# A change to a kernel

A Trainium2 kernel in Tile. Each change is traced through the code before it is run; then its result is given, and at the end why.

## The inputs

From the reference program:

~~~python
kernel_name = 'mk_gnn_resnorm_d1_gnn_r8_db2771'
_drawn_inputs = setup_inputs
def setup_inputs(seed: int=0):
    np.random.seed(seed)
    _w = jnp.asarray
    def _rec_inputs():
        import jax
        import jax.numpy as jnp
        _gk = jax.random.key(seed)
        x = -0.000202 + 1 * jax.random.normal(jax.random.fold_in(_gk, 1), (6250, 128), jnp.float32)
        _s = jax.random.randint(jax.random.fold_in(_gk, 2), (100000,), 0, 6250, jnp.int32)
        _d = jax.random.randint(jax.random.fold_in(_gk, 3), (100000,), 0, 6250, jnp.int32)
        _loop = jnp.arange(6250, dtype=jnp.int32)
        src = jnp.concatenate([_s, _d, _loop])
        dst = jnp.concatenate([_d, _s, _loop])
        _o = jnp.argsort(dst, stable=True)
        src = src[_o]
        dst = dst[_o]
        edge_attr_128 = -6.47781e-05 + 0.999943 * jax.random.normal(jax.random.fold_in(_gk, 11), (206250, 128), jnp.float32)
        return (x, src, dst, edge_attr_128)
    x, src, dst, edge_attr_128 = _rec_inputs()
    def _L0_gnn_setup():
        import jax, jax.numpy as jnp
        import numpy as np
        N_NODES = 6250
        N_EDGES = 200000
        DIM_H = 128
        N_HEADS = 8
        OUT_DIM = DIM_H // N_HEADS
        key = jax.random.key(seed)
        ks = jax.random.split(key, 7)
        scale = 1.0 / np.sqrt(DIM_H)
        return {'h': jax.random.normal(ks[0], (N_NODES, DIM_H), dtype=jnp.float32), 'edge_attr': jax.random.normal(ks[1], (N_EDGES, DIM_H), dtype=jnp.float32), 'WQ': jax.random.normal(ks[2], (DIM_H, DIM_H), dtype=jnp.float32) * scale, 'WK': jax.random.normal(ks[3], (DIM_H, DIM_H), dtype=jnp.float32) * scale, 'WV': jax.random.normal(ks[4], (DIM_H, DIM_H), dtype=jnp.float32) * scale, 'WE': jax.random.normal(ks[5], (DIM_H, DIM_H), dtype=jnp.float32) * scale, 'edge_index': jax.random.randint(ks[6], (2, N_EDGES), 0, N_NODES, dtype=jnp.int64)}
    _L0_gnn_all = _L0_gnn_setup()
    _L0_gnn_in = {k: v for k, v in _L0_gnn_all.items() if k in ('WQ', 'WK', 'WV', 'WE')}
    del _L0_gnn_all
    return {'x': x, 'src': src, 'dst': dst, 'edge_attr_128': edge_attr_128, 'L0_gnn_WQ': _L0_gnn_in['WQ'], 'L0_gnn_WK': _L0_gnn_in['WK'], 'L0_gnn_WV': _L0_gnn_in['WV'], 'L0_gnn_WE': _L0_gnn_in['WE']}
def setup_inputs(seed=0):
    import zlib
    import numpy as np
    out = dict(_drawn_inputs(seed))
    spreads = {}
    factors = {}
    for name, (base, spread) in spreads.items():
        noise = np.random.default_rng([zlib.crc32(name.encode()), seed]).standard_normal(out[name].shape)
        drawn = base * np.exp(spread * noise) if base else spread * noise
        out[name] = jnp.asarray(drawn.astype(out[name].dtype))
    for name, factor in factors.items():
        out[name] = (out[name] * factor).astype(out[name].dtype)
    return out
~~~

## The kernel

This version passes the check below.

~~~python
from contextlib import ExitStack
import concourse.bass as bass
import concourse.tile as tile
from concourse import mybir
from concourse.bass import ds
from concourse._compat import with_exitstack
F32 = mybir.dt.float32
I32 = mybir.dt.int32
BF16 = mybir.dt.bfloat16
U8 = mybir.dt.uint8
AF = mybir.ActivationFunctionType
ALU = mybir.AluOpType
AX = mybir.AxisListType
P = 128
N, E, D, H, DH = 6250, 206250, 128, 8, 16
NT = (E + P - 1) // P
EPAD = NT * P
B = 4
G = 4
HW = 64
HALF = 16
DRIFT = 24
LEFT, RIGHT = 1, 1
XC = LEFT + N + RIGHT
MW = D + H
CH = 8
GB = 13
XB = 12
LOCK = XB + 6
STEP = 3
GLEAD = 2
OHB = 3
TAIL = 8
NX = 7
LAST = NT - TAIL
QL = N // P
HEAD = 132
NG = (NT + G - 1) // G
AHEAD = 2
EB = 6
SLAG = 2
WT = 8
RC = 16
NJ = (NT + WT - 1) // WT
QW = 42
QP = 3
QROWS = QP * QW
QLOOK = 3
QREG = 16
COL0 = 26
COLP = (11, 6)
COLN = 8
COL2 = 8
COLV = 56
COLL = 8
READS = 2
RING = 4096
SUMS = 8
XT_AT = RING + P
NB = (N + P - 1) // P
def cut_batches():
    out, t = [], 0
    while t < NT:
        k = B
        if t >= NT - TAIL:
            k = 2 if NT - t > 3 else 1
        out.append(range(t, t + k))
        t += k
    return out
def column_tiles():
    batches = cut_batches()
    at = (COL0 + k * COLP[0] // COLP[1] for k in range(len(batches)))
    return [batches[b][-1] for b in at if b < len(batches) and batches[b][-1] < NT - TAIL - 4 * B]
def pair_of(t):
    return (t // (2 * G), t // G % 2) if t < LAST else (NT, 1)
def pair_start(k):
    return (2 * k * G * N + NT // 2) // NT - DRIFT
def window_start(t):
    k, half = pair_of(t)
    return QL * P + HW if k == NT else pair_start(k) + HALF * half
def q_built(j):
    return min(NB, (j * N // NJ + 3 * P - 1) // P)
@with_exitstack
def edge_attention(ctx: ExitStack, tc: tile.TileContext, x, xT, srcT, srcC, dstT, dstB, dst0, bnd, loB, onB, eaT,
                   wq, wkv, we, out, kv, qtab, qs, relD, relO):
    nc = tc.nc
    cp = ctx.enter_context(tc.tile_pool(name="const", bufs=1))
    xz = cp.tile([P, XC, 2], F32, name="xz")
    xT_sb = xz[:, :, 0]
    C0 = min(NT, HEAD)
    src_sb = [cp.tile([P, C0], I32, name="src0"), cp.tile([P, max(1, NT - C0)], I32, name="src1")]
    nc.sync.dma_start(src_sb[0], srcT[:, :C0])
    wkv_sb = cp.tile([D, 2 * D], F32, name="wkv_sb")
    nc.scalar.dma_start(wkv_sb, wkv)
    wq_sb = cp.tile([D, D], F32, name="wq_sb")
    we_sb = cp.tile([D, D], F32, name="we_sb")
    nc.scalar.dma_start(we_sb, we)
    nc.scalar.dma_start(wq_sb, wq)
    steps5 = cp.tile([P, HW], BF16, name="steps5")
    nc.sync.dma_start(steps5, onB)
    ones = cp.tile([P, 1], F32, name="ones")
    nc.vector.memset(ones, 1.0)
    iota_f = cp.tile([P, P], F32, name="iota_f")
    shift = cp.tile([P, 3 * P], F32, name="shift")
    ident = cp.tile([P, P], F32, name="ident")
    onehots = [cp.tile([P, 2, B, P], F32, name=f"onehot{i}") for i in range(OHB)]
    cnt_i = cp.tile([1, 1], I32, name="cnt_i")
    batches = cut_batches()
    nbat = len(batches)
    col_batches = [t // B for t in column_tiles()]
    col_half = (len(col_batches) + 1) // 2
    col_at = cp.tile([col_half, 2, P], I32, name="col_at")
    def src_col(t):
        return src_sb[0][:, t:t + 1] if t < C0 else src_sb[1][:, t - C0:t - C0 + 1]
    with ExitStack() as fast:
        ip = fast.enter_context(tc.tile_pool(name="init", bufs=1))
        ep = fast.enter_context(tc.tile_pool(name="edges", bufs=EB))
        cuts = [XC * i // NX for i in range(NX + 1)]
        for i, (a, b) in enumerate(zip(cuts, cuts[1:])):
            st = ep.tile([P, CH * P], F32, name="ea")
            nc.sync.dma_start(st[:, :b - a], xT[:, a:b])
            if i % 2:
                nc.vector.tensor_copy(xT_sb[:, a:b], st[:, :b - a])
            else:
                nc.scalar.copy(xT_sb[:, a:b], st[:, :b - a])
        lo_sb = ip.tile([P, 2, 2], I32, name="lo_sb")
        nc.scalar.dma_start(lo_sb, loB.rearrange("(g p) h -> p g h", p=P))
        io_i = ip.tile([P, 3 * P], I32, name="io_i")
        nc.gpsimd.iota(io_i, pattern=[[1, 3 * P]], base=-P, channel_multiplier=-1)
        io2 = ip.tile([P, P], I32, name="io2")
        nc.gpsimd.iota(io2, pattern=[[1, P]], base=0, channel_multiplier=0)
        nc.vector.tensor_scalar(shift[:HW], io_i[:HW], 0, None, op0=ALU.is_equal)
        nc.vector.tensor_scalar(shift[HW:], io_i[HW:], HALF - HW, None, op0=ALU.is_equal)
        nc.vector.tensor_scalar(ident, io_i[:, P:2 * P], 0, None, op0=ALU.is_equal)
        for h in range(2):
            for tl in onehots:
                nc.vector.memset(tl[:, h, :, HW - HW * h:P - HW * h], 0.0)
        nc.vector.tensor_copy(iota_f, io2)
        dB_sb = [ip.tile([P, WT * P], I32, name="dB_sb", bufs=1)]
        nc.scalar.dma_start(dB_sb[0][:min(P, NJ)], dstB[:min(P, NJ)])
        bnd_c = ip.tile([P, (NJ + P - 1) // P], I32, name="bnd_c")
        nc.scalar.dma_start(bnd_c, bnd[1:].rearrange("o (g p) -> p (o g)", p=P))
        starts = ip.tile([1, NJ], I32, name="starts")
        nc.scalar.dma_start(starts, dst0)
        bnd_r = ip.tile([1, NJ], I32, name="bnd_r")
        nc.scalar.dma_start(bnd_r, bnd[:1, :NJ])
        nc.vector.tensor_tensor(starts, starts, bnd_r, op=ALU.min)
        nc.vector.tensor_scalar(starts, starts, QP, None, op0=ALU.mult)
        third = ip.tile([P, 1], I32, name="third")
        nc.gpsimd.iota(third, pattern=[[0, 1]], base=0, channel_multiplier=21846)
        nc.vector.tensor_scalar(third, third, 16, None, op0=ALU.arith_shift_right)
        node = ip.tile([P, 1], F32, name="node")
        nc.vector.tensor_copy(node, third)
        cn = ip.tile([P, 16], F32, name="cn")
        nc.vector.memset(cn, 0.0)
        counts = []
        def count(rows, cl, vals, hi):
            nc.vector.tensor_scalar(cl, vals, 0.0, float(hi), op0=ALU.max, op1=ALU.min)
            nc.vector.tensor_tensor(cl, cl, vals, op=ALU.is_equal)
            nc.vector.tensor_reduce(cn[:rows, len(counts):len(counts) + 1], cl, axis=AX.X, op=ALU.add)
            counts.append(rows)
        counted = []
        def from_window(i):
            a, k = i * P, min(P, NJ - i * P)
            if i == len(dB_sb):
                dB_sb.append(ip.tile([P, WT * P], I32, name="dB_sb", bufs=1))
                nc.sync.dma_start(dB_sb[i][:k], dstB[a:a + k])
            d = dB_sb[i]
            w = ip.tile([P, 1], F32, name="wq0", bufs=2)
            nc.vector.tensor_tensor(w[:k], d[:k, :1], bnd_c[:k, i:i + 1], op=ALU.min)
            r = ip.tile([P, WT * P], BF16, name="relq", bufs=1)
            nc.vector.tensor_scalar(r[:k], d[:k], w[:k], None, op0=ALU.subtract)
            nc.sync.dma_start(relD[a:a + k], r[:k])
            cl = ep.tile([P, CH * P], F32, name="ea")
            u = ip.tile([P, 2, WT * P], BF16, name="relo", bufs=1)
            nc.vector.tensor_tensor(u[:k, 0].rearrange("p (h e) -> p h e", h=2),
                                    d[:k].rearrange("p (h e) -> p h e", h=2),
                                    lo_sb[:k, i, :, None].to_broadcast([k, 2, WT * P // 2]), op=ALU.subtract)
            nc.sync.dma_start(relO[0, a:a + k], u[:k, 0])
            nc.vector.tensor_tensor(cl[:k], u[:k, 0], u[:k, 0], op=ALU.mult)
            v = ip.tile([P, WT * P], BF16, name="relv", bufs=1)
            nc.scalar.copy(u[:k, 1], cl[:k])
            nc.sync.dma_start(relO[1, a:a + k], u[:k, 1])
            nc.vector.tensor_tensor(v[:k], cl[:k], u[:k, 1], op=ALU.subtract)
            nc.sync.dma_start(relO[2, a:a + k], v[:k])
            counted.append((k, u, r))
        def count_window():
            k, u, r = counted.pop(0)
            cl = ep.tile([P, CH * P], F32, name="ea")
            count(k, cl[:k], r[:k], QW - 1)
            count(k, cl[:k], u[:k, 0], HW - 1)
        def late_loads():
            if NT > C0:
                nc.sync.dma_start(src_sb[1], srcT[:, C0:])
        def count_inside():
            nc.vector.tensor_reduce(cn[:, :1], cn, axis=AX.X, op=ALU.add)
            pc = psT.tile([1, 1], F32, name="pc", tag="oT")
            nc.tensor.matmul(pc, cn[:, :1], ones, start=True, stop=True)
            nc.vector.tensor_copy(cnt_i, pc)
        gp = fast.enter_context(tc.tile_pool(name="gather", bufs=GB))
        wp = fast.enter_context(tc.tile_pool(name="work", bufs=3))
        sp = fast.enter_context(tc.tile_pool(name="sums", bufs=7))
        psE = fast.enter_context(tc.tile_pool(name="psE", bufs=1, space=bass.MemoryType.PSUM))
        psQ = fast.enter_context(tc.tile_pool(name="psQ", bufs=1, space=bass.MemoryType.PSUM))
        psT = fast.enter_context(tc.tile_pool(name="psT", bufs=2, space=bass.MemoryType.PSUM))
        psA = fast.enter_context(tc.tile_pool(name="psA", bufs=2, space=bass.MemoryType.PSUM))
        psX = fast.enter_context(tc.tile_pool(name="psX", bufs=1, space=bass.MemoryType.PSUM))
        psO = fast.enter_context(tc.tile_pool(name="psO", bufs=1, space=bass.MemoryType.PSUM))
        rows5 = [cp.tile([P, WT * P], BF16, name=f"rows5{i}") for i in range(3)]
        for tl in rows5:
            nc.vector.memset(tl, 1.0)
        exp_p = psX.tile([P, B, H], F32, name="exp_p")
        def pair_bank(i, name, shape):
            pool, tag = ((psE, "eps"), (psT, "oT"), (psQ, "qps"), (psT, "oT"))[i % 4]
            return pool.tile(shape, F32, name=name, tag=tag)
        KB = 4
        def table(b0):
            st = ep.tile([P, CH * P], F32, name="ea").rearrange("p (k f) -> p k f", k=KB)
            blocks = range(b0, min(NB, b0 + KB))
            for b in blocks:
                n = min(P, N - b * P)
                ps = pair_bank(b, "kvacc", [P, 2 * D])
                made = nc.tensor.matmul(ps[:n], xT_sb[:, LEFT + b * P:LEFT + b * P + n], wkv_sb,
                                        start=True, stop=True)
                if b % 2:
                    nc.vector.tensor_copy(st[:n, b - b0, :], ps[:n])
                else:
                    nc.scalar.copy(st[:n, b - b0, :], ps[:n])
            full = [b for b in blocks if (b + 1) * P <= N]
            if full:
                nc.sync.dma_start(
                    kv[b0 * P:(b0 + len(full)) * P].rearrange("(b p) f -> p b f", p=P),
                    st[:, :len(full), :])
            if len(full) < len(blocks):
                b = blocks[-1]
                nc.sync.dma_start(kv[b * P:N], st[:N - b * P, b - b0, :])
            return made
        manual = []
        xbs, stores, norms, pending, ready, finished, loaded_x = {}, [], [], [], [], [], set()
        built, qwork, loaded, regs, rels = [], [], {}, [], {}
        def q_rows(q):
            n = min(P, N - q * P)
            ps = psT.tile([P, D], F32, name="qrows", tag="oT")
            nc.tensor.matmul(ps[:n], xT_sb[:, LEFT + q * P:LEFT + q * P + n], wq_sb, start=True, stop=True)
            yield ps
            st = wp.tile([P, QP, D], BF16, name="qst", bufs=2)
            r1 = wp.tile([P, D], F32, name="qr1", bufs=2)
            yield nc.vector.tensor_copy(st[:n, 0, :], ps[:n])
            yield nc.vector.tensor_tensor(r1[:n], ps[:n], st[:n, 0, :], op=ALU.subtract)
            yield nc.vector.tensor_copy(st[:n, 1, :], r1[:n])
            yield nc.vector.tensor_tensor(st[:n, 2, :], r1[:n], st[:n, 1, :], op=ALU.subtract)
            nc.sync.dma_start(qs[q * P * QP:(q * P + n) * QP].rearrange("(p s) f -> p s f", s=QP), st[:n])
            built.append(q)
        def build_q(until, now):
            while qwork or (now and len(built) < until):
                if not qwork:
                    qwork.append(q_rows(len(built)))
                if next(qwork[0], None) is None:
                    qwork.pop()
                if not now:
                    break
        def load_q(j):
            if j >= NJ or j in loaded:
                return
            if j % QREG == 0:
                regs[:] = nc.values_load_multi_w_load_instructions(
                    starts[0:1, j:min(NJ, j + QREG)], engines=(mybir.EngineType.SP,),
                    min_val=0, max_val=(N - QW) * QP,
                    skip_runtime_bounds_check_because="starts are bounded by bnd")[1]
            loaded[j] = wp.tile([QROWS, D], BF16, name="qw", bufs=QLOOK + 2)
            nc.sync.dma_start(loaded[j], qs[ds(regs[j % QREG], QROWS), :])
        def load_rel(c):
            if c in rels or c * RC >= NT:
                return
            n = min(RC, NT - c * RC) * P
            rels[c] = wp.tile([QROWS, RC * P], BF16, name="relb", bufs=2)
            nc.sync.dma_start(rels[c][:, :n], relD.rearrange("j e -> (j e)")[None, c * RC * P:c * RC * P + n]
                              .to_broadcast([QROWS, n]))
        chunks, aggs, sums, st8, expanded = {}, {}, {}, {}, {}
        ohs, ohTs = {}, {}
        def load_chunk(c):
            if c in chunks or c * CH >= NT:
                return
            n = min(CH, NT - c * CH) * P
            tl = ep.tile([P, CH * P], F32, name="ea")
            nc.sync.dma_start(tl[:, :n], eaT[:, c * CH * P:c * CH * P + n])
            chunks[c] = tl
        def ea_tiles(t, n):
            load_chunk(t // CH)
            j = t % CH * P
            return chunks[t // CH][:, j:j + n * P]
        def lag(b):
            return max(STEP, 12 - (b - LOCK) // 16)
        col_tiles, xz_bytes = {}, xz.rearrange("p n z -> p (n z)").bitcast(U8)
        used = [0]
        copied, projected = [0, 0], []
        mid = P - COLV
        few, pairs2 = -(-mid // COLN), COLV // COL2
        cut = [mid * i // few for i in range(few + 1)] + [mid + COL2 * (i + 1) for i in range(pairs2)]
        pieces = list(zip(cut, cut[1:]))
        kinds = [pieces[:few], pieces[few:]]
        ahead, read = [[], []], [0, 0]
        def addresses(v):
            while len(ahead[v]) < 1 + READS and read[v] < len(col_batches) * len(kinds[v]):
                k, j = divmod(read[v], len(kinds[v]))
                read[v] += 1
                i, j = kinds[v][j]
                ahead[v].append(nc.values_load_multi_w_load_instructions(
                    col_at[k % col_half:k % col_half + 1, k // col_half, i:j],
                    engines=((mybir.EngineType.Activation, mybir.EngineType.DVE)[v],),
                    min_val=XT_AT + 8 * LEFT - 4, max_val=XT_AT + 8 * (LEFT + N - 1),
                    skip_runtime_bounds_check_because="edges name nodes")[1])
        def columns(b, v, part=1.0):
            mine = kinds[v]
            due = int((b + part - 1 - COL0 + COLL) * len(mine) * COLP[1] / COLP[0] + 1e-6)
            while copied[v] < min(due, len(col_batches) * len(mine)):
                k, j = divmod(copied[v], len(mine))
                addresses(v)
                at = ahead[v].pop(0)
                copied[v] += 1
                if k not in col_tiles:
                    col_tiles[k] = wp.tile([P, P], F32, name="xcol", bufs=6)
                to, (i, e) = col_tiles[k].bitcast(U8), mine[j]
                if v:
                    for c in range(0, e - i, 2):
                        nc.vector.tensor_tensor(to[:, 4 * (i + c):4 * (i + c) + 8], xz_bytes[:, ds(at[c] - XT_AT, 8)],
                                                xz_bytes[:, ds(at[c + 1] - XT_AT, 8)], op=ALU.bitwise_or)
                else:
                    for c in range(e - i):
                        nc.scalar.copy(to[:, 4 * (i + c):4 * (i + c) + 4], xz_bytes[:, ds(at[c] - XT_AT, 4)])
        def project_columns(b):
            if b not in col_batches:
                return
            g = gathered[b]
            k = col_batches.index(b)
            pk = psT.tile([P, 2 * D], F32, name="colkv", tag="oT")
            nc.tensor.matmul(pk, col_tiles.pop(k), wkv_sb, start=True, stop=True)
            projected.append((g, pk))
        def place_columns():
            while projected:
                g, pk = projected.pop()
                nc.scalar.copy(g[:, B - 1, :], pk)
        def gather(b, made=None):
            rows, f = (x, D) if b < XB else (kv, 2 * D)
            g = gp.tile([P, B, 2 * D], F32, name="kvrows")
            for i, t in enumerate(batches[b]):
                if b in col_batches and i == B - 1:
                    continue
                k = min(P, (E - t * P + 63) // 64 * 64)
                if k < P:
                    nc.vector.memset(g[k:, i, :], 0.0)
                ins = nc.gpsimd.indirect_dma_start(
                    out=g[:k, i, :f], out_offset=None, in_=rows,
                    in_offset=bass.IndirectOffsetOnAxis(ap=src_col(t)[:k], axis=0))
                if i == 0 and b >= LOCK:
                    made = expanded[b - lag(b)]
                if i == 0 and made is not None:
                    tc.add_manual_dep(ins.ins, made.ins.name,
                                      mybir.DependencyInfo(mybir.DependencyClass.Sync, mybir.DependencyReason.DATA),
                                      reason="gathers keep to TensorE's pace")
            return g
        def project(g, n):
            pt = psT.tile([P, B, P], F32, name="xtps", tag="oT")
            for i in range(n):
                nc.tensor.transpose(pt[:, i, :], g[:, i, :D], ident)
            xgT = wp.tile([P, B, P], F32, name="xgT", tag="kq", bufs=2)
            nc.scalar.copy(xgT[:, :n], pt[:, :n])
            for i in range(0, n, 2):
                k = min(2, n - i)
                pk = pair_bank(i // 2, "kvps", [P, 2, 2 * D])
                for j in range(k):
                    nc.tensor.matmul(pk[:, j, :], xgT[:, i + j, :], wkv_sb, start=True, stop=True)
                nc.scalar.copy(g[:, i:i + k, :], pk[:, :k, :])
        def pairs(b):
            return 2 if b % 2 == 0 and b + 1 < nbat and batches[b + 1][-1] < LAST else 1
        def load_rows(c):
            if c < NJ:
                nc.sync.dma_start(rows5[c % 3][:3], relO[:, c])
        marks = {}
        def stage_0(b):
            if b in ohs:
                return
            t0, n, k = batches[b][0], len(batches[b]), pairs(b)
            m = psO.tile([P, 2 * B, HW], F32, name="marks")
            for i in range(n if k == 1 else 2 * B):
                e0 = (t0 + i) % WT * P
                nc.tensor.matmul(m[:, i, :], rows5[(t0 + i) // WT % 3][:, e0:e0 + P], steps5, start=True, stop=True)
            oh = onehots[used[0] % OHB]
            used[0] += 1
            h = pair_of(t0)[1]
            for i in range(k):
                ohs[b + i] = oh[:, h + i]
            marks[b] = m, oh, h, n, k
        def mark(b):
            if b not in marks:
                return
            m, oh, h, n, k = marks.pop(b)
            base = oh[:, h, :n, HW * h:HW * h + HW]
            if k == 2:
                (p_, *dims) = [list(x) for x in base.ap]
                base = bass.AP(tensor=base.tensor, offset=base.offset, ap=[p_, [B * P + HW, 2], *dims])
                m = m.rearrange("p (k b) w -> p k b w", k=2)
            else:
                m = m[:, :n]
            nc.scalar.activation(base, m, AF.Relu)
        def stage_0t(b):
            if b in ohTs:
                return
            t0, n, k = batches[b][0], len(batches[b]), pairs(b)
            ohT = wp.tile([QROWS, 2 * B * P], BF16, name="onehotT", bufs=3)
            e0 = t0 % RC * P
            w = n * P if k == 1 else 2 * B * P
            nc.vector.tensor_scalar(ohT[:, :w], rels[t0 // RC][:, e0:e0 + w], node[:QROWS], None,
                                    op0=ALU.is_equal)
            for i in range(k):
                ohTs[b + i] = ohT[:, i * B * P:i * B * P + n * P]
        def stage_a(b, g):
            t0, n = batches[b][0], len(batches[b])
            if b < XB:
                project(g, n)
            ohT = ohTs.pop(b)
            pq = psQ.tile([P, B, D], F32, name="qps")
            for i in range(n):
                expanded[b] = nc.tensor.matmul(pq[:, i, :], ohT[:, i * P:i * P + P], loaded[t0 // WT],
                                               start=True, stop=True)
            pe = psE.tile([P, B, D], F32, name="eps")
            ea = ea_tiles(t0, n)
            for i in range(n):
                nc.tensor.matmul(pe[:, i, :], ea[:, i * P:i * P + P], we_sb, start=True, stop=True)
            st8[b] = [n, g, pq, pe]
        def stage_b(b):
            n, g, pq, pe = st8[b]
            t0 = wp.tile([P, B, D], F32, name="kq", bufs=2)
            nc.vector.tensor_tensor(t0[:, :n], g[:, :n, :D], pq[:, :n], op=ALU.mult)
            yield
            nc.vector.tensor_tensor(t0[:, :n], t0[:, :n], pe[:, :n], op=ALU.mult)
            yield
            sc = wp.tile([P, B, H], F32, name="sc")
            nc.vector.tensor_reduce(sc[:, :n], t0[:, :n].rearrange("p b (h d) -> p b h d", h=H),
                                    axis=AX.X, op=ALU.add)
            yield
            nc.vector.tensor_scalar(sc[:, :n], sc[:, :n], -20.0, 20.0, op0=ALU.max, op1=ALU.min)
            st8[b] = [n, g, sc]
        def weigh(b):
            n, g, sc = st8[b]
            nc.scalar.activation(exp_p[:, :n], sc[:, :n], AF.Exp, scale=0.25)
            m = wp.tile([P, B, MW], F32, name="msg")
            nc.scalar.activation(m[:, :n, D:], sc[:, :n], AF.Exp, scale=0.25)
            st8[b] = [n, g, m]
        def windows(q):
            return [(k, pair_start(k) - q * P) for k in range(min(NT, LAST + 2 * G - 1) // (2 * G))
                    if -HW - HALF < pair_start(k) - q * P < P]
        def add_windows(ps, q, first, stop):
            parts = windows(q)
            for i, (k, s) in enumerate(parts):
                nc.tensor.matmul(ps, shift[:, P - s:2 * P - s], sums[k // 2][:, k % 2],
                                 start=first and i == 0, stop=stop and i == len(parts) - 1)
        fins = {}
        def finish(q):
            ps = psT.tile([P, MW], F32, name="finps", tag="oT")
            add_windows(ps, q, True, True)
            if q % 2 == 0:
                fins[q] = sp.tile([P, 2, MW], F32, name="fin", bufs=2)
            fin = fins[q - q % 2]
            nc.scalar.copy(fin[:, q % 2], ps)
            if q % 2:
                q -= 1
                pending.append(layernorm(nc, sp, fins.pop(q), xbs.pop(q), out, q, 2, stores))
        def messages(b):
            n, g, m = st8[b]
            nc.vector.tensor_tensor(
                m[:, :n, :D].rearrange("p b (h d) -> p b h d", h=H),
                g[:, :n, D:].rearrange("p b (h d) -> p b h d", h=H),
                exp_p[:, :n, :, None].to_broadcast([P, n, H, DH]), op=ALU.mult)
        def stage_c(b):
            (n, g, m), oh = st8.pop(b), ohs.pop(b)
            for i in range(n):
                t = batches[b][i]
                k, half = pair_of(t)
                q = t * N // NT // P
                if q % 2 == 0 and q < NB and q not in loaded_x:
                    loaded_x.add(q)
                    xbs[q] = load_x(nc, sp, x, q, min(2, NB - q))
                final = k == NT
                u = k if final else k // 2
                first = u not in aggs
                if first:
                    aggs[u] = psA.tile([P, 2, MW], F32, name="agg")
                    if final:
                        add_windows(aggs[u][:, 0], QL, True, False)
                tail = k == NT if t == NT - 1 else pair_of(t + 1)[0] != k
                nc.tensor.matmul(aggs[u][:, 0 if final else k % 2], oh[:, i, :], m[:, i, :],
                                 start=not final and t % (2 * G) == 0, stop=tail)
                if tail and final:
                    norms.extend(pending)
                    pending.clear()
                    while norms:
                        fill()
                    norms.append(layernorm(nc, sp, aggs.pop(u)[:, :1], xbs.pop(QL), out, QL, 1, stores))
                elif tail and (k % 2 == 1 or t == LAST - 1):
                    sums[u] = sp.tile([P, 2, MW], F32, name="sum", bufs=SUMS)
                    nc.scalar.copy(sums[u][:, :k % 2 + 1], aggs.pop(u)[:, :k % 2 + 1])
                    while len(finished) < QL and all(v // 2 <= u for v, _ in windows(len(finished))):
                        ready.append(len(finished))
                        finished.append(u)
        gathered = {b: gather(b) for b in range(2)}
        for b0 in range(0, NB, KB):
            made = table(b0)
            if b0 < 4 * KB:
                a = XC * b0 // (4 * KB)
                nc.vector.memset(xz[:, a:XC * (b0 + KB) // (4 * KB), 1], 0.0)
            if b0 == 2 * KB:
                load_chunk(0)
            for b in range(len(gathered), min(XB, nbat)):
                if (b - 2 if b < 5 else b) * KB > b0:
                    break
                gathered[b] = gather(b, made=made)
        assert len(gathered) == min(XB, nbat)
        from_window(0)
        build_q(q_built(QLOOK + 2), True)
        nc.sync.dma_start(col_at, srcC.rearrange("(h p) e -> p h e", h=2))
        nc.vector.tensor_scalar(col_at, col_at, 8, XT_AT + 8 * LEFT, op0=ALU.mult, op1=ALU.add)
        odd = col_at[:, :, mid:].rearrange("k h (c z) -> k h c z", z=2)[:, :, :, 1]
        nc.vector.tensor_scalar(odd, odd, 4, None, op0=ALU.subtract)
        load_rel(0)
        load_rows(0)
        load_rows(1)
        for j in range(QLOOK):
            load_q(j)
        def fill(rows=True):
            if qwork and rows:
                build_q(0, False)
            elif norms and next(norms[0], None) is None:
                norms.pop(0)
        held = []
        for b in range(nbat + 3):
            if b >= XB and not manual:
                manual.append(fast.enter_context(tc.manual_schedule()))
            held += [(b + SLAG, store) for store in stores]
            stores.clear()
            if held and (held[0][0] <= b or b >= nbat):
                held.pop(0)[1]()
            if b < nbat:
                load_chunk(batches[b][0] // CH + EB - 3)
                load_rel(batches[b][0] // RC + 1)
                if batches[b][0] % WT == 0:
                    load_rows(batches[b][0] // WT + 2)
                load_q(batches[b][0] // WT + QLOOK)
                g = gathered.pop(b)
                if b == min(XB, nbat - 1):
                    late_loads()
                if b == 14:
                    from_window(1)
                if b == 12:
                    count_window()
                if b == 24:
                    count_window()
                if b == 0:
                    stage_0t(0)
                stage_a(b, g)
                stage_0(b)
                if b + GLEAD < nbat and b + GLEAD not in gathered:
                    gathered[b + GLEAD] = gather(b + GLEAD)
            norms.extend(pending)
            pending.clear()
            for _ in range(len(ready) if b >= nbat - 2 else 1):
                if ready:
                    finish(ready.pop(0))
            steps = stage_b(b - 1) if 0 <= b - 1 < nbat else iter(())
            next(steps, None)
            if b + 1 < nbat:
                stage_0t(b + 1)
            if b < nbat and b % 2 == 0:
                columns(b, 1, 0.3)
            fill(False)
            next(steps, None)
            if b < nbat:
                columns(b, 1, 0.55)
            fill()
            next(steps, None)
            if b < nbat:
                columns(b, 1, 0.8)
            fill()
            if b < nbat:
                columns(b, 1)
            fill()
            next(steps, None)
            if 0 <= b - 2 < nbat:
                messages(b - 2)
            if 0 <= b - 1 < nbat:
                weigh(b - 1)
            if b < nbat:
                mark(b)
            place_columns()
            if b < nbat:
                columns(b, 0)
            if 0 <= b - 2 < nbat:
                stage_c(b - 2)
            if b < nbat:
                project_columns(b + GLEAD)
                build_q(q_built(min(NJ - 1, batches[b][0] // WT + QLOOK + 2)), True)
                if not qwork and len(built) < q_built(
                        min(NJ - 1, batches[min(nbat - 1, b + 3)][0] // WT + QLOOK + 2)):
                    qwork.append(q_rows(len(built)))
                    next(qwork[0])
            if b == min(60, nbat):
                count_inside()
            if b == min(80, nbat + 1):
                inside = nc.values_load(cnt_i[0:1, 0:1], min_val=0, max_val=2 * EPAD,
                                        skip_runtime_bounds_check_because="two counts of EPAD edges")
        assert not ready and len(finished) == QL
        while norms:
            fill()
        for store in [f for _, f in held] + stores:
            store()
    with tc.If(inside != 2 * E):
        any_order(tc, x, xT_sb, srcT, dstT, eaT, wq_sb, we_sb, iota_f, out, kv, qtab)
@with_exitstack
def any_order(ctx, tc, x, xT_sb, srcT, dstT, eaT, wq_sb, we_sb, iota_f, out, kv, qtab):
    nc = tc.nc
    ap = ctx.enter_context(tc.tile_pool(name="any", bufs=1))
    lp = ctx.enter_context(tc.tile_pool(name="anyl", bufs=2))
    ps1 = ctx.enter_context(tc.tile_pool(name="anyps", bufs=2, space=bass.MemoryType.PSUM))
    for b in range(NB):
        n = min(P, N - b * P)
        ps = ps1.tile([P, D], F32, name="qtps")
        nc.tensor.matmul(ps[:n], xT_sb[:, LEFT + b * P:LEFT + b * P + n], wq_sb, start=True, stop=True)
        st = lp.tile([P, D], F32, name="qts")
        nc.scalar.copy(st[:n], ps[:n])
        nc.sync.dma_start(qtab[b * P:b * P + n], st[:n])
    acc = ap.tile([P, NB, MW], F32, name="acc")
    nc.vector.memset(acc, 0.0)
    with tc.For_i(0, NT, 1) as t:
        ea = lp.tile([P, P], F32, name="aea")
        nc.sync.dma_start(ea, eaT[:, ds(t * P, P)])
        si = lp.tile([P, 1], I32, name="asi")
        nc.sync.dma_start(si, srcT[:, ds(t, 1)])
        di = lp.tile([P, 1], I32, name="adi")
        nc.sync.dma_start(di, dstT[:, ds(t, 1)])
        df = lp.tile([P, 1], F32, name="adf")
        nc.vector.tensor_copy(df, di)
        qi = lp.tile([P, 1], I32, name="aqi")
        nc.vector.tensor_scalar(qi, df, 0.0, None, op0=ALU.max)
        g = lp.tile([P, 2 * D], F32, name="ag")
        nc.gpsimd.indirect_dma_start(out=g[:], out_offset=None, in_=kv,
                                     in_offset=bass.IndirectOffsetOnAxis(ap=si[:, 0:1], axis=0))
        gq = lp.tile([P, D], F32, name="agq")
        nc.gpsimd.indirect_dma_start(out=gq[:], out_offset=None, in_=qtab,
                                     in_offset=bass.IndirectOffsetOnAxis(ap=qi[:, 0:1], axis=0))
        pe = ps1.tile([P, D], F32, name="aeps")
        nc.tensor.matmul(pe, ea, we_sb, start=True, stop=True)
        nc.vector.tensor_tensor(gq, gq, g[:, :D], op=ALU.mult)
        nc.vector.tensor_tensor(gq, gq, pe, op=ALU.mult)
        sc = lp.tile([P, H], F32, name="asc")
        nc.vector.tensor_reduce(sc, gq.rearrange("p (h d) -> p h d", h=H), axis=AX.X, op=ALU.add)
        nc.vector.tensor_scalar(sc, sc, -20.0, 20.0, op0=ALU.max, op1=ALU.min)
        m = lp.tile([P, MW], F32, name="amsg")
        nc.scalar.activation(m[:, D:], sc, AF.Exp, scale=0.25)
        nc.vector.tensor_tensor(m[:, :D].rearrange("p (h d) -> p h d", h=H),
                                g[:, D:].rearrange("p (h d) -> p h d", h=H),
                                m[:, D:, None].to_broadcast([P, H, DH]), op=ALU.mult)
        dq = lp.tile([P, NB], F32, name="adq")
        nc.vector.tensor_scalar(dq, iota_f[:, :NB], -float(P), df, op0=ALU.mult, op1=ALU.add)
        oh = lp.tile([P, NB, P], F32, name="aoh", bufs=1)
        nc.vector.tensor_tensor(oh, iota_f[:, None, :].to_broadcast([P, NB, P]),
                                dq[:, :, None].to_broadcast([P, NB, P]), op=ALU.is_equal)
        for b0 in range(0, NB, 3):
            k = min(3, NB - b0)
            pa = ps1.tile([P, 3, MW], F32, name="aagg")
            for b in range(k):
                nc.tensor.matmul(pa[:, b, :], oh[:, b0 + b, :], m, start=True, stop=True)
            nc.vector.tensor_tensor(acc[:, b0:b0 + k, :], acc[:, b0:b0 + k, :], pa[:, :k, :], op=ALU.add)
    for b in range(NB):
        stores = []
        for _ in layernorm(nc, lp, acc[:, b:b + 1, :], load_x(nc, lp, x, b, 1), out, b, 1, stores):
            pass
        stores[0]()
def load_x(nc, sp, x, q, k):
    n = min(P, N - q * P)
    xb = sp.tile([P, k, D], F32, name="xb", bufs=2)
    nc.sync.dma_start(xb[:n], x[q * P:q * P + (k - 1) * P + n].rearrange("(b p) f -> p b f", p=n))
    return xb
def layernorm(nc, sp, agg, xb, out, q, k, stores):
    n = min(P, N - q * P)
    def new(name, *w):
        return sp.tile([P, k, *w], F32, name=name, bufs=2)
    rz, h, st, mv, v, y, vh, w = (new(*a) for a in (
        ("rz", H), ("h", D), ("st", 6), ("mv", 2), ("v", 1), ("y", 1), ("vh", 1), ("w", 1)))
    vec = nc.vector
    yield vec.tensor_scalar(rz[:n], agg[:n, :, D:], 1e-6, None, op0=ALU.add)
    yield vec.reciprocal(rz[:n], rz[:n])
    yield vec.tensor_tensor(h[:n].rearrange("p b (h d) -> p b h d", h=H),
                            agg[:n, :, :D].rearrange("p b (h d) -> p b h d", h=H),
                            rz[:n, :, :, None].to_broadcast([n, k, H, DH]), op=ALU.mult)
    yield vec.tensor_tensor(h[:n], h[:n], xb[:n], op=ALU.add)
    for i in range(k):
        yield vec.bn_stats(st[:n, i], h[:n, i])
    for i in range(k):
        yield vec.bn_aggr(mv[:n, i], st[:n, i])
    yield vec.tensor_scalar(v[:n], mv[:n, :, 1:2], 1e-5, None, op0=ALU.add)
    yield vec.tensor_scalar(y[:n].bitcast(I32), v[:n].bitcast(I32), -0.5, float(0x5F3759DF),
                            op0=ALU.mult, op1=ALU.add)
    yield vec.tensor_scalar(vh[:n], v[:n], -0.5, None, op0=ALU.mult)
    for _ in range(3):
        yield vec.tensor_tensor(w[:n], y[:n], y[:n], op=ALU.mult)
        yield vec.tensor_tensor(w[:n], w[:n], vh[:n], op=ALU.mult)
        yield vec.scalar_tensor_tensor(y[:n], w[:n], 1.5, y[:n], op0=ALU.add, op1=ALU.mult)
    for i in range(k):
        yield vec.tensor_scalar(h[:n, i], h[:n, i], mv[:n, i, 0:1], y[:n, i], op0=ALU.subtract, op1=ALU.mult)
    stores.append(lambda: nc.sync.dma_start(
        out[q * P:q * P + (k - 1) * P + n].rearrange("(b p) f -> p b f", p=n), h[:n]))
def on_rows():
    import ml_dtypes
    import numpy as np
    j = np.arange(HW, dtype=np.float32)
    c = 1 - j * j
    hi = c.astype(ml_dtypes.bfloat16)
    rows = np.zeros((P, HW), ml_dtypes.bfloat16)
    rows[:5] = [2 * j, -np.ones_like(j), -np.ones_like(j), hi, c - hi.astype(np.float32)]
    return rows
def kernel(x, src, dst, edge_attr_128, L0_gnn_WQ, L0_gnn_WK, L0_gnn_WV, L0_gnn_WE):
    import numpy as np
    import concourse.bacc as bacc
    from concourse.bass_utils import run_bass_kernel_spmd
    x = np.ascontiguousarray(x)
    src, dst, ea = np.asarray(src), np.asarray(dst), np.asarray(edge_attr_128)
    xT = np.zeros((D, XC), x.dtype)
    xT[:, LEFT:LEFT + N] = x.T
    srcT = np.zeros(EPAD, src.dtype)
    srcT[:E] = src
    dstT = np.full(EPAD, -1, dst.dtype)
    dstT[:E] = dst
    eaT = np.zeros((D, EPAD), ea.dtype)
    eaT[:, :E] = ea.T
    arrays = {
        "x": x,
        "xT": xT,
        "srcT": np.ascontiguousarray(srcT.reshape(NT, P).T),
        "srcC": np.ascontiguousarray(srcT.reshape(NT, P)[(column_tiles() + [0])[:(len(column_tiles()) + 1) // 2 * 2]]),
        "dstT": np.ascontiguousarray(dstT.reshape(NT, P).T),
        "dstB": np.concatenate([dstT, np.full(NJ * WT * P - EPAD, -1, dst.dtype)]).reshape(NJ, WT * P),
        "dst0": np.ascontiguousarray(dstT[None, ::WT * P]),
        "bnd": np.broadcast_to(
            np.array([min(N, P * q_built(j)) - QW for j in range((NJ + P - 1) // P * P)], np.int32),
            (2, (NJ + P - 1) // P * P)).copy(),
        "loB": np.array([window_start(min(g, NG - 1) * G) for g in range((NJ + P - 1) // P * P * 2)],
                        np.int32).reshape(-1, 2),
        "onB": on_rows(),
        "eaT": eaT,
        "wq": np.ascontiguousarray(L0_gnn_WQ),
        "wkv": np.ascontiguousarray(np.concatenate([np.asarray(L0_gnn_WK), np.asarray(L0_gnn_WV)], 1)),
        "we": np.ascontiguousarray(L0_gnn_WE),
    }
    nc = bacc.Bacc("TRN2", target_bir_lowering=False, num_devices=1, dynamic_dma_scratch_size=RING)
    args = {k: nc.dram_tensor(k, a.shape, mybir.dt.from_np(a.dtype), kind="ExternalInput").ap()
            for k, a in arrays.items()}
    args["out"] = nc.dram_tensor("out", (N, D), F32, kind="ExternalOutput").ap()
    args["kv"] = nc.dram_tensor("kv", (N, 2 * D), F32, kind="Internal").ap()
    args["qs"] = nc.dram_tensor("qs", (N * QP, D), BF16, kind="Internal").ap()
    args["relO"] = nc.dram_tensor("relO", (3, NJ, WT * P), BF16, kind="Internal").ap()
    args["relD"] = nc.dram_tensor("relD", (NJ, WT * P), BF16, kind="Internal").ap()
    args["qtab"] = nc.dram_tensor("qtab", (N, D), F32, kind="Internal").ap()
    with tile.TileContext(nc) as tc:
        edge_attention(tc, **args)
    r = run_bass_kernel_spmd(nc, [arrays], core_ids=[0])
    return r.results[0]["out"]
~~~

## The check

Each version is built for the chip and then run in the instruction-level simulator with its race detector on. The run must end, and the outputs must be finite and agree with the reference within bounds. A version can fail by a data race, a semaphore race, a deadlock, NaN or inf, wrong values, a read of memory that it has not written, or a refusal by the build. The simulator fills memory that was never written with NaN and refuses most reads of bytes that still belong to an earlier tile. Tile gives a tile its slot at its first write; tiles of one tag take their slots in the order in which the code first writes them, while other ready work may be reordered; a deadlock over slots is found when the kernel is built. The race detector takes semaphore waits and drains, with what follows from them, as order. Queue order serves between TensorE's matmuls and transposes, except in the row-tile case below; on another engine it does not order a compute instruction's write after an earlier compute instruction's read, whatever the distance. It also counts as data races, when nothing orders them, two engines on one PSUM bank and 32-partition quadrant, reads included; two matmuls from different row tiles of one tiling mode into one bank and quadrant; and two Pool instructions in which different Q7 cores both read or both write the same 16 partitions, the cores being counted from each operand's start partition. A wait on an engine's compute instruction covers its earlier compute instructions. Most reads of SBUF or PSUM bytes last written under another tensor's name are refused, padding included.

## Change 1, to the kernel above

~~~diff
--- before.py
+++ after.py
@@ -48,12 +48,10 @@
 QLOOK = 3
 QREG = 16
 COL0 = 26
-COLP = (11, 6)
-COLN = 8
-COL2 = 8
-COLV = 56
+COLP = (2, 1)
+COLN = 16
+COLV = 64
 COLL = 8
-READS = 2
 RING = 4096
 SUMS = 8
 XT_AT = RING + P
@@ -71,6 +69,16 @@
     batches = cut_batches()
     at = (COL0 + k * COLP[0] // COLP[1] for k in range(len(batches)))
     return [batches[b][-1] for b in at if b < len(batches) and batches[b][-1] < NT - TAIL - 4 * B]
+def col_runs(v):
+    n = len(column_tiles()) * (P - COLV, COLV)[v]
+    return -(-n // (COLN * P))
+def column_runs(srcT, v):
+    import numpy as np
+    cols = srcT.reshape(NT, P)[column_tiles()]
+    cols = (cols[:, :P - COLV], cols[:, P - COLV:])[v].ravel()
+    runs = np.zeros((col_runs(v) * P, COLN), cols.dtype)
+    runs.ravel()[:len(cols)] = cols
+    return np.ascontiguousarray(runs.reshape(col_runs(v), P, COLN).transpose(1, 0, 2).reshape(P, -1))
 def pair_of(t):
     return (t // (2 * G), t // G % 2) if t < LAST else (NT, 1)
 def pair_start(k):
@@ -81,7 +89,7 @@
 def q_built(j):
     return min(NB, (j * N // NJ + 3 * P - 1) // P)
 @with_exitstack
-def edge_attention(ctx: ExitStack, tc: tile.TileContext, x, xT, srcT, srcC, dstT, dstB, dst0, bnd, loB, onB, eaT,
+def edge_attention(ctx: ExitStack, tc: tile.TileContext, x, xT, srcT, srcA, srcV, dstT, dstB, dst0, bnd, loB, onB, eaT,
                    wq, wkv, we, out, kv, qtab, qs, relD, relO):
     nc = tc.nc
     cp = ctx.enter_context(tc.tile_pool(name="const", bufs=1))
@@ -108,8 +116,7 @@
     batches = cut_batches()
     nbat = len(batches)
     col_batches = [t // B for t in column_tiles()]
-    col_half = (len(col_batches) + 1) // 2
-    col_at = cp.tile([col_half, 2, P], I32, name="col_at")
+    col_at = [cp.tile([P, col_runs(v), COLN], I32, name=f"col_at{v}") for v in range(2)]
     def src_col(t):
         return src_sb[0][:, t:t + 1] if t < C0 else src_sb[1][:, t - C0:t - C0 + 1]
     with ExitStack() as fast:
@@ -294,40 +301,49 @@
         col_tiles, xz_bytes = {}, xz.rearrange("p n z -> p (n z)").bitcast(U8)
         used = [0]
         copied, projected = [0, 0], []
-        mid = P - COLV
-        few, pairs2 = -(-mid // COLN), COLV // COL2
-        cut = [mid * i // few for i in range(few + 1)] + [mid + COL2 * (i + 1) for i in range(pairs2)]
-        pieces = list(zip(cut, cut[1:]))
-        kinds = [pieces[:few], pieces[few:]]
-        ahead, read = [[], []], [0, 0]
+        share = [P - COLV, COLV]
+        ahead, read, at_hand = [[], []], [0, 0], [None, None]
         def addresses(v):
-            while len(ahead[v]) < 1 + READS and read[v] < len(col_batches) * len(kinds[v]):
-                k, j = divmod(read[v], len(kinds[v]))
-                read[v] += 1
-                i, j = kinds[v][j]
+            while len(ahead[v]) < 2 and read[v] < len(col_batches) * share[v]:
+                r = read[v] // COLN
+                read[v] += COLN
                 ahead[v].append(nc.values_load_multi_w_load_instructions(
-                    col_at[k % col_half:k % col_half + 1, k // col_half, i:j],
+                    col_at[v][r % P:r % P + 1, r // P],
                     engines=((mybir.EngineType.Activation, mybir.EngineType.DVE)[v],),
                     min_val=XT_AT + 8 * LEFT - 4, max_val=XT_AT + 8 * (LEFT + N - 1),
                     skip_runtime_bounds_check_because="edges name nodes")[1])
-        def columns(b, v, part=1.0):
-            mine = kinds[v]
-            due = int((b + part - 1 - COL0 + COLL) * len(mine) * COLP[1] / COLP[0] + 1e-6)
-            while copied[v] < min(due, len(col_batches) * len(mine)):
-                k, j = divmod(copied[v], len(mine))
+        def column(at, n, dt):
+            at = at.with_bounds(min_val=XT_AT + 8 * LEFT - 4, max_val=XT_AT + 8 * (LEFT + N - 1),
+                                guaranteed_mod_val=0, out_of_modulus=4)
+            return xz_bytes[:, ds(at - XT_AT, n)].bitcast(dt)
+        def due(b, v, part):
+            n = int((b + part - 1 - COL0 + COLL) * COLP[1] * share[v] / COLP[0] + 1e-6) // (1 + v) * (1 + v)
+            return min(n, len(col_batches) * share[v])
+        def copy(v):
+            c, (k, i) = copied[v] % COLN, divmod(copied[v], share[v])
+            if c == 0:
                 addresses(v)
-                at = ahead[v].pop(0)
-                copied[v] += 1
-                if k not in col_tiles:
-                    col_tiles[k] = wp.tile([P, P], F32, name="xcol", bufs=6)
-                to, (i, e) = col_tiles[k].bitcast(U8), mine[j]
-                if v:
-                    for c in range(0, e - i, 2):
-                        nc.vector.tensor_tensor(to[:, 4 * (i + c):4 * (i + c) + 8], xz_bytes[:, ds(at[c] - XT_AT, 8)],
-                                                xz_bytes[:, ds(at[c + 1] - XT_AT, 8)], op=ALU.bitwise_or)
-                else:
-                    for c in range(e - i):
-                        nc.scalar.copy(to[:, 4 * (i + c):4 * (i + c) + 4], xz_bytes[:, ds(at[c] - XT_AT, 4)])
+                at_hand[v] = ahead[v].pop(0)
+            copied[v] += 1 + v
+            if k not in col_tiles:
+                col_tiles[k] = wp.tile([P, P], F32, name="xcol", bufs=6)
+            to, at = col_tiles[k], at_hand[v]
+            if v:
+                i += share[0]
+                nc.vector.tensor_tensor(to.bitcast(I32)[:, i:i + 2], column(at[c], 8, I32),
+                                        column(at[c + 1], 8, I32), op=ALU.bitwise_or)
+            else:
+                nc.scalar.copy(to[:, i:i + 1], column(at[c], 4, F32))
+        def columns(b, part=1.0):
+            while copied[0] < due(b, 0, part):
+                copy(0)
+        def run(b, part):
+            if due(b, 1, part) - copied[1] >= COLN // 2:
+                for i in range(COLN // 2):
+                    if i == COLN // 4:
+                        yield
+                    if copied[1] < len(col_batches) * share[1]:
+                        copy(1)
         def project_columns(b):
             if b not in col_batches:
                 return
@@ -428,13 +444,15 @@
             for i in range(n):
                 nc.tensor.matmul(pe[:, i, :], ea[:, i * P:i * P + P], we_sb, start=True, stop=True)
             st8[b] = [n, g, pq, pe]
-        def stage_b(b):
+        def products(b):
             n, g, pq, pe = st8[b]
             t0 = wp.tile([P, B, D], F32, name="kq", bufs=2)
             nc.vector.tensor_tensor(t0[:, :n], g[:, :n, :D], pq[:, :n], op=ALU.mult)
             yield
             nc.vector.tensor_tensor(t0[:, :n], t0[:, :n], pe[:, :n], op=ALU.mult)
-            yield
+            st8[b] = [n, g, t0]
+        def scores(b):
+            n, g, t0 = st8[b]
             sc = wp.tile([P, B, H], F32, name="sc")
             nc.vector.tensor_reduce(sc[:, :n], t0[:, :n].rearrange("p b (h d) -> p b h d", h=H),
                                     axis=AX.X, op=ALU.add)
@@ -518,9 +536,10 @@
         assert len(gathered) == min(XB, nbat)
         from_window(0)
         build_q(q_built(QLOOK + 2), True)
-        nc.sync.dma_start(col_at, srcC.rearrange("(h p) e -> p h e", h=2))
-        nc.vector.tensor_scalar(col_at, col_at, 8, XT_AT + 8 * LEFT, op0=ALU.mult, op1=ALU.add)
-        odd = col_at[:, :, mid:].rearrange("k h (c z) -> k h c z", z=2)[:, :, :, 1]
+        for v in range(2):
+            nc.sync.dma_start(col_at[v], (srcA, srcV)[v].rearrange("p (r c) -> p r c", c=COLN))
+            nc.vector.tensor_scalar(col_at[v], col_at[v], 8, XT_AT + 8 * LEFT, op0=ALU.mult, op1=ALU.add)
+        odd = col_at[1].rearrange("p r (c z) -> p (r c) z", z=2)[:, :, 1]
         nc.vector.tensor_scalar(odd, odd, 4, None, op0=ALU.subtract)
         load_rel(0)
         load_rows(0)
@@ -533,7 +552,8 @@
             elif norms and next(norms[0], None) is None:
                 norms.pop(0)
         held = []
-        for b in range(nbat + 3):
+        for b in range(nbat + 4):
+            on = b < nbat
             if b >= XB and not manual:
                 manual.append(fast.enter_context(tc.manual_schedule()))
             held += [(b + SLAG, store) for store in stores]
@@ -566,36 +586,33 @@
             for _ in range(len(ready) if b >= nbat - 2 else 1):
                 if ready:
                     finish(ready.pop(0))
-            steps = stage_b(b - 1) if 0 <= b - 1 < nbat else iter(())
-            next(steps, None)
-            if b + 1 < nbat:
+            made = products(b - 1) if 0 <= b - 1 < nbat else iter(())
+            summed = scores(b - 2) if 0 <= b - 2 < nbat else iter(())
+            next(made, None)
+            if on:
+                for _ in run(b, 0.5):
+                    pass
+            fill(False)
+            next(made, None)
+            next(summed, None)
+            if on:
+                for _ in run(b, 1.0):
+                    pass
+            if b + 1 < nbat and (b % 2 or b + 1 >= nbat - TAIL):
                 stage_0t(b + 1)
-            if b < nbat and b % 2 == 0:
-                columns(b, 1, 0.3)
-            fill(False)
-            next(steps, None)
-            if b < nbat:
-                columns(b, 1, 0.55)
             fill()
-            next(steps, None)
-            if b < nbat:
-                columns(b, 1, 0.8)
             fill()
-            if b < nbat:
-                columns(b, 1)
             fill()
-            next(steps, None)
+            next(summed, None)
+            if 0 <= b - 3 < nbat:
+                messages(b - 3)
             if 0 <= b - 2 < nbat:
-                messages(b - 2)
-            if 0 <= b - 1 < nbat:
-                weigh(b - 1)
-            if b < nbat:
-                mark(b)
+                weigh(b - 2)
             place_columns()
             if b < nbat:
-                columns(b, 0)
-            if 0 <= b - 2 < nbat:
-                stage_c(b - 2)
+                columns(b)
+            if 0 <= b - 3 < nbat:
+                stage_c(b - 3)
             if b < nbat:
                 project_columns(b + GLEAD)
                 build_q(q_built(min(NJ - 1, batches[b][0] // WT + QLOOK + 2)), True)
@@ -736,7 +753,8 @@
         "x": x,
         "xT": xT,
         "srcT": np.ascontiguousarray(srcT.reshape(NT, P).T),
-        "srcC": np.ascontiguousarray(srcT.reshape(NT, P)[(column_tiles() + [0])[:(len(column_tiles()) + 1) // 2 * 2]]),
+        "srcA": column_runs(srcT, 0),
+        "srcV": column_runs(srcT, 1),
         "dstT": np.ascontiguousarray(dstT.reshape(NT, P).T),
         "dstB": np.concatenate([dstT, np.full(NJ * WT * P - EPAD, -1, dst.dtype)]).reshape(NJ, WT * P),
         "dst0": np.ascontiguousarray(dstT[None, ::WT * P]),
~~~

### Trace

1. The diff, hunk by hunk.
- Constants: `COLP` (11,6) to (2,1), `COLN` 8 to 16, `COLV` 56 to 64; `COL2` and `READS` go. `col_batches` becomes 26, 28, 30, ...
- New host helpers `col_runs`, `column_runs`: source indices of the column tiles, laid out as runs of 16 per partition.
- Signature: `srcC` replaced by `srcA`, `srcV`.
- `col_at` becomes two tiles `[P, col_runs(v), COLN]` I32.
- `addresses`, `column`, `due`, `copy`, `columns`, `run`: 16 registers per load; copies into `xcol` now use F32 and I32 views in place of U8.
- `stage_b` split into `products` (tag `kq`, banks `qps`, `eps`) and `scores` (tag `sc`).
- Setup: two DMAs and scalings for `col_at[v]`; the `odd` subtraction covers `col_at[1]`.
- Main loop: `nbat + 4` trips; `scores`/`weigh` at b-2, `messages`/`stage_c` at b-3; `stage_0t(b + 1)` made conditional; the lines `if b < nbat: mark(b)` are removed.
- Host arrays: `srcA`, `srcV`.

2. The removed `mark(b)`. Who writes the one-hot windows now? The writers of `onehots` in the passing kernel are two.
- The setup memset `nc.vector.memset(tl[:, h, :, HW - HW * h:P - HW * h], 0.0)`. For h=0 it covers columns 64:128, for h=1 columns 0:64.
- `mark`, whose `nc.scalar.activation(base, m, AF.Relu)` writes `oh[:, h, :n, HW * h:HW * h + HW]`: columns 0:64 for h=0 and 64:128 for h=1, both halves when k=2.

The two sets are complements. The diff deletes `if b < nbat:` / `mark(b)` after `weigh`, and no added line calls `mark`. The lines with `stage_a(b, g)` and `stage_0(b)` are unchanged, and they stand without it. `mark` is still defined but has no caller, so columns 0:64 of half 0 and 64:128 of half 1 have no writer in any of the three tiles.

3. The reader of those bytes. `stage_0(0)` sets `oh = onehots[0]`, h = `pair_of(0)[1]` = 0, k = 2, so `ohs[0] = oh[:, 0]` and `ohs[1] = oh[:, 1]`. On trip b=3, `stage_c(0)` issues `nc.tensor.matmul(aggs[u][:, ...], oh[:, i, :], m[:, i, :], ...)` with i=0. The stationary operand is `onehot0[:, 0, 0, 0:128]`, and its columns 0:64 were never written. Trip 4 reads `onehot0[:, 1, i, 64:128]`, also unwritten. Trips 5 and 7 do the same with `onehot1` and `onehot2`. The read occurs on every schedule. By the check's list it is a read of memory the kernel has not written. If the NaN fill were passed on, the `agg` partitions 0:64 would become NaN, then `sums`, `finish` and `out`. The fallback under `tc.If(inside != 2 * E)` depends on counts from `relq` and `relo`, which the diff leaves alone, so it does not come in to rewrite the output.

4. Does the build stop earlier over the `marks` PSUM tile? `psO` has `bufs=1`, and each `stage_0` makes `psO.tile([P, 2 * B, HW], F32, name="marks")`, 2048 bytes, one bank. It now has writers only: eight matmuls with `start=True`. A tile is released after all its accessors, here those eight matmuls, so the next `marks` takes the slot after them. All are TensorE instructions with full 128-row operands, and the check accepts queue order between such. No cycle and no race arise from it.

5. Slot counts under the longer pipeline.
- `kq`, bufs=2. From b=12 on, t0(b-1) is written on trip b and last read by the reduce in `scores` on trip b+1. On trip b+1 `products(b)` writes first, so two are live, and t0(b-2) was freed on trip b. For b<12, `project` adds `xgT`. The write order is xgT0, xgT1, t0(0), xgT2, t0(1), xgT3. xgT2 needs the slot of xgT1, freed by trip 1's matmuls. t0(1) needs the slot of t0(0), whose reader `scores(0)` is traced later in trip 2 on the same engine. Those trips precede `tc.manual_schedule()`, so ready work may be reordered: the reduce needs only t0(0) and an `sc` slot, and can go first. The last such case is t0(10) on trip 11, still before manual mode. On trip 12, t0(11) follows xgT11 in the order xgT11, t0(10), t0(11), and takes the slot that t0(10) does not hold, which is free by then.
- `kvrows`, 13 slots. Gathers 0 to 11 are up front; `gather(12)` on trip 10 takes the thirteenth slot; `gather(13)` on trip 11 needs g0, freed by `messages(0)` on trip 3. Enough.
- `msg` (3): written on trip b+2, read on trip b+3. `sc` is written and read within one trip.
- `exp_p`: `messages(b - 3)` reads it before `weigh(b - 2)` overwrites it, the same order as before, shifted by one.

6. `stage_0t` schedule. `stage_0t(0)` covers 0 and 1; an odd b builds b+1 and b+2. NT = 1612, LAST = 1604, batches 0 to 400 hold four tiles, and the tail is 2,2,2,1,1, so nbat = 406. For b=400, `batches[401][-1]` = 1605 is not below LAST, so k=1. The clause `b + 1 >= nbat - TAIL` (398) calls it on every trip from 397, so `ohTs.pop(b)` always finds its entry.

7. Column copies. A batch qualifies while 4b+3 < 1588, so b = 26 to 396 in steps of 2: 186 tiles. 186·64 = 11904 = 744 runs of 16, so `col_runs` = 6 and run r sits at partition r % 128, slot r // 128, matching the host transpose. `due(b, v, 1.0)` = (b-18)·32. Tile k is projected at the end of trip 24+2k, when due is 192+64k, above the 64(k+1) needed. `run` copies 16 columns per call, twice a trip, which is the 32 due. The last tile needs 11904, reached on trip 390, before trip 394. At most three or four `xcol` tiles are live against six slots. The pair OR gives [x_a|0, 0|x_b] from addresses 8a and 8b-4, both multiples of 4, as the modulus claims. The builder's side of `with_bounds` and the register budget for 48 live addresses per engine are not printed.

8. Drain: `stage_c(405)` falls on trip 408, inside `range(nbat + 4)`. `xb` (bufs=2) and the `norms` pacing keep four `fill` calls per trip. SBUF growth is two tiles of 384 bytes against one of 1024 removed.

9. Weighing. The slot counts, the column layout and the drain close on the printed lines. The missing call to `mark` is a certain fault: `stage_c(0)` on trip 3 loads `onehot0[:, 0, 0, 0:64]`, bytes with no writer, on every schedule. A refusal at build over registers rests on unprinted behaviour and ranks below it. NaN in the output is the consequence of the same read and would come later. The forecast is a failure by a read of never-written SBUF at the first aggregation matmul.

Verdict before the run: it reads memory that it has not written, or goes out of bounds (chance of passing: 2 in 100).

### Result

The version read memory that it had not written, or went out of bounds.

~~~text
RuntimeError: Attempt to read data for sbuf tensor onehot0_75 (id: 17) accessed memory that's partially uninitialized
~~~

## Trying a fix

Steps 2 and 3 found this: the message's `onehot0_75` is `onehots[0]`, partially uninitialized without `mark`. Restoring the call must respect the new lag: 402, 404 and 405 reuse one-hots that 399, 401 and 402 still need, so `mark(b)` belongs after `stage_c(b - 3)`.

~~~diff
--- before.py
+++ after.py
@@ -615,4 +615,5 @@
                 stage_c(b - 3)
             if b < nbat:
+                mark(b)
                 project_columns(b + GLEAD)
                 build_q(q_built(min(NJ - 1, batches[b][0] // WT + QLOOK + 2)), True)
~~~

Every window is written on trip b and read on trip b+3, and `marks` is read before the next `stage_0`. With `OHB` 3, the tail's three reuses follow their last readers in program order; at the old place before `stage_c` they would have overwritten them. No tile or register is added. The remaining risk is a second fault that the early stop hid, in the column copies or their bounded addresses. Chance of passing: 85 in 100.

The patched version passed the check.

The run confirms that the windows are written before they are read; the patched version was not run on a chip. The patch cures the fault and gives up no part of the change. "Every window is written on trip b and read on trip b+3" is false for a pair's second half, read on trip b+4. The tail overwrite follows from the code.

## Why change 1 failed

The deciding rule is the check's own: a matmul's read of operand bytes that nothing has written is refused. The setup memset and `mark` each write one half of every one-hot's columns, and `stage_c` reads all 128.

Before the change `mark(b)` was called on every trip with `b < nbat`, two trips ahead of `stage_c(b)`, which also kept the three tiles of `onehots` enough through the tail.

By the code a chip would be harmed too (not run): leftover SBUF bytes would serve as the weights that sum messages into nodes.

The trace in hindsight. Steps 2 and 3 decided it.

One count in step 7 is false: "48 live addresses per engine". `addresses` refills `ahead[v]` to two runs of 16 only at `c == 0`, after the previous run's copies are issued, so 32 in program order.

Step 7 left `with_bounds` and the register budget to unprinted builder code; the build accepted both. Step 5 said that t0(1) "needs the slot of t0(0)"; the slot of xgT2 frees as well, and the build found no slot deadlock. The "eight matmuls" of step 4 hold for a pair only: batch 400 writes `marks` with four, and batches 401 to 405 with two or one.

The trace did not weigh `OHB` = 3 against `stage_c` running a trip later. That matters in the tail, where each batch takes a one-hot of its own, and it decides on which side of `stage_c(b - 3)` the restored `mark(b)` belongs. The patched version puts it on the safe side.

To carry over. When a pipelined loop body is rewritten, list the stage calls before and after; for any call that vanished, find which bytes only it wrote and which instruction still reads them, above all in tiles that a setup memset covers only in part. Before putting the call back, count the buffers again against the new distance from write to read, tail included.
